# A change to a kernel

A Trainium2 kernel in raw Bass. Each change is traced through the code before it is run; then its result is given, and at the end why.

## The kernel

This version passes the check below. Parts that the changes do not touch are left out, as marked.

~~~python
from contextlib import ExitStack
import concourse.bass as bass
from concourse import mybir
F32 = mybir.dt.float32
F32R = mybir.dt.float32r
I32 = mybir.dt.int32
ALU = mybir.AluOpType
ACT = mybir.ActivationFunctionType
AX_X = mybir.AxisListType.X
P = 128
BATCH, SEQ, C = 32, 64, 256
HEADS = 16
D = C // HEADS
F = 4 * C
TILES = 4
GTOK = TILES * P
GROUPS = BATCH * SEQ // GTOK
BT = P // SEQ
BG = TILES * BT
NT = GROUPS * TILES
CK = C // P
HC = HEADS // CK
FJ = F // P
PAIRS = HEADS // 2
ROWS = 4
R = P // ROWS
SCALE = float(D) ** -0.5
EPS = 1e-6
MASKED = -1.0e30
DOWN_LAG = 3
WCH = 1024
QK_AT, V_AT = 0, CK * 2 * C
W1_AT = V_AT + CK * C
W2_AT = W1_AT + CK * 2 * F
W_COLS = W2_AT + FJ * C
W_STARTS = (0, WCH, *range(W1_AT, W_COLS, WCH))
W_ENDS = W_STARTS[1:] + (W_COLS,)
W_CHUNKS = len(W_STARTS)
W_LO_DVE = (7,)
SCALE_B, SHIFT_B, NORM_W, MLP_B1 = 0, CK, 2 * CK, 3 * CK
VEC_COLS = 3 * CK + 2 * FJ
def block_kernel(nc, x, cond_t, mask, weights, proj_w, mod_w, vecs, rows, out):
    x_v = x.rearrange("(g t p) c -> g p t c", g=GROUPS, t=TILES)
    out_v = out.rearrange("(n p) c -> n p c", p=P)
    with ExitStack() as ctx:
        def sb(name, shape, dt=F32):
            return ctx.enter_context(nc.sbuf_tensor(name, shape, dt))
        def ps(name, shape):
            return ctx.enter_context(nc.psum_tensor(name, shape, F32))
        def sem(name):
            return ctx.enter_context(nc.semaphore(name))
        w_hi = sb("w_hi", [P, W_COLS], F32R)
        w_lo = sb("w_lo", [P, W_COLS], F32R)
        w_raw = sb("w_raw", [P, 2, WCH])
        w_pr = sb("w_pr", [P, CK, C])
        vec = sb("vec", [P, VEC_COLS])
# ... lines 57 to 81 left out
        x_inv = sb("x_inv", [P, TILES])
        x1 = sb("x1", [P, TILES, C])
        x1_nrm = sb("x1_nrm", [P, TILES, C])
        x1_ssq = sb("x1_ssq", [P, TILES])
        x1_pow = sb("x1_pow", [P, TILES])
        x1_inv = sb("x1_inv", [P, TILES])
        y = sb("y", [P, TILES, C])
        h_full = sb("h_full", [P, CK, GTOK])
        h1_hi = sb("h1_hi", [P, CK, GTOK], F32R)
        h1_lo = sb("h1_lo", [P, CK, GTOK], F32R)
        h2_hi = sb("h2_hi", [P, CK, GTOK], F32R)
        h2_lo = sb("h2_lo", [P, CK, GTOK], F32R)
        q_eo = sb("q_eo", [P, CK, BG, 2, SEQ])
        k_t = sb("k_t", [P, CK, GTOK])
        s_max = sb("s_max", [P, ROWS, BT * CK])
        m_hl = sb("m_hl", [P, ROWS, R], F32R)
        m_t = sb("m_t", [P, P], F32R)
        p_t = sb("p_t", [P, 2, ROWS, CK, 2, SEQ])
        v_m = sb("v_m", [P, TILES, PAIRS, 4, D])
        ones_m = sb("ones_m", [P, 4, D])
        sum_inv = sb("sum_inv", [P, BT, CK, SEQ])
        o_t = sb("o_t", [P, CK, P])
        gate = sb("gate", [P, 2, GTOK])
        half_b1 = sb("half_b1", [P, FJ])
        g_hi = sb("g_hi", [P, FJ, GTOK], F32R)
        g_lo = sb("g_lo", [P, FJ, GTOK], F32R)
        gate_tanh = w_raw[:, :, 0:GTOK]
        cond_tanh = y[:, 0, 0:CK * BATCH].rearrange("p (k b) -> p k b", k=CK)
        table_warm = y[:, 1, 0:1]
        mod_sb = p_t[:, 1].rearrange("p r c h q -> p (r c h q)").rearrange("p (s k n) -> p s k n", s=2, k=CK)
        ps_a = ps("ps_a", [P, ROWS, 512])
        ps_c = ps("ps_c", [P, 2, 512])
        ps_m = ps("ps_m", [P, 2, 512])
        wqk = [w[:, QK_AT:V_AT].rearrange("p (k n) -> p k n", k=CK) for w in (w_hi, w_lo)]
        wv = [w[:, V_AT:W1_AT].rearrange("p (k n) -> p k n", k=CK) for w in (w_hi, w_lo)]
        w1 = [w[:, W1_AT:W2_AT].rearrange("p (k n) -> p k n", k=CK) for w in (w_hi, w_lo)]
        w2 = [w[:, W2_AT:W_COLS].rearrange("p (j n) -> p j n", j=FJ) for w in (w_hi, w_lo)]
        h1, h2, g_t = (h1_hi, h1_lo), (h2_hi, h2_lo), (g_hi, g_lo)
        ps_o = ps_c[:, :, 0:P].rearrange("p b (c q) -> p b c q", c=CK)
        ps_sum = ps_c[:, :, P:2 * P].rearrange("p b (c q) -> p b c q", c=CK)
        ps_proj = ps_c[:, 0, 2 * P:2 * P + C]
        ps_max = ps_a[:, 0, 2 * P:3 * P]
        PARTS = ((0, 0), (0, 1), (1, 0))
        vec_loaded, rows_loaded, cond_loaded = sem("vec_loaded"), sem("rows_loaded"), sem("cond_loaded")
        mask_loaded, mod_loaded = sem("mask_loaded"), sem("mod_loaded")
        w_loaded = [sem("w_loaded_even"), sem("w_loaded_odd")]
        w_hi_done = sem("w_hi_done")
        w_lo_dve, w_lo_pool = sem("w_lo_dve"), sem("w_lo_pool")
        ident_ready, consts_ready = sem("ident_ready"), sem("consts_ready")
        consts_built, mask_step, mod_step = sem("consts_built"), sem("mask_step"), sem("mod_step")
        exp_tab_done, exp_tab_ready = sem("exp_tab_done"), sem("exp_tab_ready")
        cond_silu, mod_done, heads_ready = sem("cond_silu"), sem("mod_done"), sem("heads_ready")
        zeroed = sem("zeroed")
# ... lines 135 to 142 left out
        st_done, exp_done = sem("st_done"), sem("exp_done")
        v_done, v_copied = sem("v_done"), sem("v_copied")
        pv_done = sem("pv_done")
        sum_inverted, o_done = sem("sum_inverted"), sem("o_done")
# ... lines 147 to 158 left out
        block = ctx.enter_context(nc.Block())
        is0 = lambda g: isinstance(g, int) and g == 0
        def wait_w_lo(eng, s):
            if s in W_LO_DVE:
                eng.wait_ge(w_lo_dve, W_LO_DVE.index(s) + 1)
            else:
                eng.wait_ge(w_lo_pool, s + 1 - sum(v <= s for v in W_LO_DVE))
        last_banks = [ps_a[:, 2, 0:C], ps_a[:, 3, 0:C], ps_c[:, 0, 0:C], ps_c[:, 1, 0:C]]
        def v_bank(g, t):
            return (ps_m[:, t // 2] if is0(g) else ps_a[:, 2 + t // 2])[:, (t % 2) * C:(t % 2 + 1) * C]
        def k_bank(g, c):
            return ps_m[:, c, :] if g == 1 else ps_a[:, 2 + c, :]
        def row_tile(r):
            return slice(r * R, (r + 1) * R)
        @block.sync
        def _(sp):
            def load_x(g):
                if not is0(g):
                    sp.wait_ge(x_normed, TILES * g)
                    sp.wait_ge(x_biased, TILES * g)
                src = x_v[g] if isinstance(g, int) else x_v[bass.ds(g, 1)].rearrange("a p t c -> (a p) t c")
                sp.dma_start(x_in[:], src).then_inc(x_loaded, 16)
            def load_w(s):
                if s >= 2:
                    wait_w_lo(sp, s - 2)
                at, end = W_STARTS[s], W_ENDS[s]
                sp.dma_start(w_raw[:, s % 2, 0:end - at], weights[:, at:end]).then_inc(w_loaded[s % 2], 16)
            load_x(0)
            sp.dma_start(vec[:], vecs).then_inc(vec_loaded, 16)
# ... lines 188 to 196 left out
            load_x(1)
            for s in range(4, W_CHUNKS):
                load_w(s)
            def store_y(g):
                for t in range(TILES):
                    n = TILES * g + t
                    sp.wait_ge(ps_m_read, n + 2)
                    dst = out_v[n] if isinstance(n, int) else out_v[bass.ds(n, 1)].rearrange("a p c -> (a p) c")
                    sp.dma_start(dst, y[:, t, :]).then_inc(y_free, 16)
            for g in range(1, GROUPS - 1):
# ... lines 207 to 212 left out
        def _(pe):
            def product(dst, lhs, rhs, lhs_at, rhs_at, n):
                for k in range(n):
                    for a, b in PARTS:
                        last = pe.matmul(dst, lhs[a][:, k, lhs_at], rhs[b][:, k, rhs_at],
                                         start=(k == 0 and (a, b) == PARTS[0]),
                                         stop=(k == n - 1 and (a, b) == PARTS[-1]))
                return last
            def keep_warm(n, bank=ps_c):
                for _ in range(n):
                    pe.matmul(bank[:, 1, 3 * P:4 * P], ident[:], ident[:], start=True, stop=True)
            def modulation():
                pe.wait_ge(cond_silu, 1)
                pe.wait_ge(mod_loaded, 16)
                for s in range(2):
                    for m in range(CK):
                        for k in range(CK):
                            last = pe.matmul(ps_m[:, s, m * BATCH:(m + 1) * BATCH],
                                             mod_sb[:, s, k, m * P:(m + 1) * P], cond[:, k, :],
                                             start=(k == 0), stop=(k == CK - 1))
                    last.then_inc(mod_done, 1)
            def exp_table():
                pe.wait_ge(mask_step, 5)
                for b in range(BT):
                    rows_ = slice(b * SEQ, (b + 1) * SEQ)
                    mine = ident[0:BATCH, 0:BATCH].rearrange("s (n b) -> s b n", b=BT)[:, b, :]
                    pe.matmul(ps_c[rows_, 0, 0:NT], mask_bias[0:BATCH, :], mine, start=True, stop=True)
                    last = pe.matmul(ps_c[rows_, 0, NT:2 * NT], seq_scale[0:BATCH, :].broadcast_to([BATCH, SEQ]), mine,
                                     start=True, stop=True)
                last.then_inc(exp_tab_done, 1)
            def x_transposed(g, bank=ps_a):
                if bank is ps_m:
                    pe.wait_ge(v_copied, TILES)
                elif not is0(g):
                    pe.wait_ge(exp_done, TILES * g)
                for t in range(TILES):
                    pe.wait_ge(x_normed, TILES * g + t + 1)
                    for c in range(CK):
                        last = pe.transpose(bank[:, c, t * P:(t + 1) * P], x_nrm[:, t, c * P:(c + 1) * P], ident[:])
                        if t == TILES - 1:
                            last.then_inc(xt_done, 1)
            def k_proj(g, chunks=range(CK)):
                pe.wait_ge(h1_lo_done, CK * g + CK)
                if g == 1:
                    pe.wait_ge(h1_scaled, 2 * CK)
                for c in chunks:
                    product(k_bank(g, c), wqk, h1, slice(C + c * P, C + (c + 1) * P), slice(0, GTOK), CK)\
                        .then_inc(k_done, 1)
            def q_proj(g):
                pe.wait_ge(h1_scaled, CK * g + CK)
                if g == 1:
                    pe.wait_ge(exp_done, TILES)
                for c in range(CK):
                    product(ps_a[:, c, :], wqk, h1, slice(c * P, (c + 1) * P), slice(0, GTOK), CK).then_inc(q_done, 1)
            def v_proj(g, tiles):
                for t in tiles:
                    if is0(g):
                        pe.wait_ge(ps_m_read, 1)
                    else:
                        pe.wait_ge(k_copied, CK * g + t // 2 + 1)
                    product(v_bank(g, t), h1, wv, slice(t * P, (t + 1) * P), slice(0, C), CK).then_inc(v_done, 1)
            def scores(g, t):
                n = TILES * g + t
                if t == 0:
                    pe.wait_ge(q_copied, 2 * CK * (g + 1))
                    pe.wait_ge(k_copied, CK * (g + 1))
                    if not is0(g):
                        pe.wait_ge(v_copied, TILES * (g + 1))
                else:
                    pe.wait_ge(exp_done, n)
                for b in range(BT):
                    for r in range(ROWS):
                        s = r * R + BT * n + b
                        pe.matmul(ps_a[:, r, b * P:(b + 1) * P], ident_r[row_tile(r), s:s + 1].broadcast_to([R, P]),
                                  mask_row[row_tile(r), :].unsqueeze(1).broadcast_to([R, CK, SEQ]),
                                  start=(b == 0), stop=False)
                for c in range(CK):
                    for b in range(BT):
                        for r in range(ROWS):
                            at = slice(t * P + b * SEQ, t * P + (b + 1) * SEQ)
                            last = pe.matmul(ps_a[:, r, b * P + c * SEQ:b * P + (c + 1) * SEQ],
                                             q_eo[row_tile(r), c, BT * t + b].rearrange("p h q -> p (h q)"),
                                             k_t[row_tile(r), c, at], start=False,
                                             stop=(c == CK - 1 and b == BT - 1))
                last.then_inc(s_done, 1)
            def max_transposed(g, t):
                pe.wait_ge(max_split, TILES * g + t + 1)
                pe.transpose(ps_max, m_hl[:].bitcast(F32).rearrange("p r i -> p (r i)"), ident[:]).then_inc(maxt_done, 1)
            def scores_t(g, t):
                pe.wait_ge(maxt_copied, TILES * g + t + 1)
                for c in range(CK):
                    for r in range(ROWS):
                        pe.matmul(ps_a[:, r, 2 * P + c * P:2 * P + (c + 1) * P],
                                  sel[row_tile(r), c].rearrange("p b k -> p (b k)"), m_t[row_tile(r), :],
                                  start=(c == 0), stop=False)
                for c in range(CK):
                    for b in range(BT):
                        for r in range(ROWS):
                            at = slice(t * P + b * SEQ, t * P + (b + 1) * SEQ)
                            last = pe.matmul(ps_a[b * SEQ:(b + 1) * SEQ, r, 2 * P + c * P:2 * P + (c + 1) * P],
                                             k_t[row_tile(r), c, at],
                                             q_eo[row_tile(r), c, BT * t + b].rearrange("p h q -> p (h q)"),
                                             start=False, stop=(c == CK - 1))
                last.then_inc(st_done, 1)
            def p_times_v(g, t):
                n = TILES * g + t
                pe.wait_ge(exp_done, n + 1)
                if is0(n):
                    pe.wait_ge(exp_tab_ready, 1)
                    pe.wait_ge(v_copied, TILES)
                elif t == 0:
                    pe.wait_ge(h2_scaled, CK * g)
                else:
                    pe.wait_ge(o_done, n)
                    pe.wait_ge(x1_done, n)
                for hp in range(2):
                    for r in range(ROWS):
                        for b in range(BT):
                            seq = slice(b * SEQ, (b + 1) * SEQ)
                            pe.matmul(ps_c[row_tile(r), b, P:2 * P],
                                      ones_m[seq, 2 * hp:2 * hp + 2, :].rearrange("p h d -> p (h d)"),
                                      p_t[seq, n % 2, r, :, hp, :], start=(hp == 0), stop=(hp == 1))
                for c in range(CK):
                    for hp in range(2):
                        for r in range(ROWS):
                            for b in range(BT):
                                seq = slice(b * SEQ, (b + 1) * SEQ)
                                last = pe.matmul(ps_c[row_tile(r), b, c * SEQ:(c + 1) * SEQ],
                                                 v_m[seq, t, c * ROWS + r, 2 * hp:2 * hp + 2, :]
                                                 .rearrange("p h d -> p (h d)"),
                                                 p_t[seq, n % 2, r, c, hp, :], start=(hp == 0), stop=(hp == 1))
                last.then_inc(pv_done, 1)
            def projection(g, t):
                n = TILES * g + t
                pe.wait_ge(o_done, n + 1)
                if is0(n):
                    pe.wait_ge(pr_loaded, 16)
                for k in range(CK):
                    last = pe.matmul(ps_proj, o_t[:, k, :], w_pr[:, k, :], start=(k == 0), stop=(k == CK - 1))
                last.then_inc(proj_done, 1)
            def x1_transposed(g):
                pe.wait_ge(x1_normed, TILES * g + TILES)
                pe.wait_ge(x1_done, TILES * g + TILES)
                for c in range(CK):
                    for t in range(TILES):
                        last = pe.transpose(ps_c[:, c, t * P:(t + 1) * P], x1_nrm[:, t, c * P:(c + 1) * P], ident[:])
                    last.then_inc(x1t_done, 1)
            def mlp_gate(m, j, bank=ps_m, ahead=0):
                n = FJ * m + j
                if j == 0:
                    pe.wait_ge(h2_lo_done, CK * m + CK)
                if j <= ahead and bank is ps_m:
                    pe.wait_ge(ps_m_read, TILES * m + 1)
                elif j > ahead:
                    pe.wait_ge(gate_read, n - ahead)
                product(bank[:, 0, :], w1, h2, slice(j * P, (j + 1) * P), slice(0, GTOK), CK).then_inc(gate_done, 1)
            def mlp_up(m, j, bank=ps_m, ahead=0):
                n = FJ * m + j
                if j > ahead:
                    pe.wait_ge(up_read, n - ahead)
                product(bank[:, 1, :], w1, h2, slice(F + j * P, F + (j + 1) * P), slice(0, GTOK), CK)\
                    .then_inc(up_done, 1)
            def mlp_down(m, t, js=range(FJ)):
                n = TILES * m + t
                if js[0] == 0:
                    if t == 0:
                        pe.wait_ge(gate_read, FJ * m + FJ)
                    elif t == 1:
                        pe.wait_ge(up_read, FJ * m + FJ)
                    else:
                        pe.wait_ge(ps_m_read, n)
                for j in js:
                    if t == 0:
                        wait_g(m, j)
                    last = down_chunk(m, t, j, ps_m[:, t % 2, 0:C])
                if js[-1] == FJ - 1:
                    last.then_inc(down_done, 1)
            def wait_g(m, j):
                pe.wait_ge((g_lo_even, g_lo_odd)[j % 2], FJ // 2 * m + j // 2 + 1)
            def down_chunk(m, t, j, dst):
                for a, b in PARTS:
                    last = pe.matmul(dst, g_t[a][:, j, t * P:(t + 1) * P], w2[b][:, j, :],
                                     start=(j == 0 and (a, b) == PARTS[0]), stop=(j == FJ - 1 and (a, b) == PARTS[-1]))
                return last
            def last_mlp(m):
                for step in range(FJ + DOWN_LAG):
                    if step < FJ:
                        mlp_gate(m, step, (ps_a, ps_m)[step % 2], 1)
                        mlp_up(m, step, (ps_a, ps_m)[step % 2], 1)
                    j = step - DOWN_LAG
                    if j >= 0:
                        wait_g(m, j)
                        for t in range(TILES):
                            last = down_chunk(m, t, j, last_banks[t])
                            if j == FJ - 1:
                                last.then_inc(down_done, 1)
            def early(more):
                return 2 if more else 6
            def stage_x(g, m, more):
                for t in range(TILES):
                    mlp_gate(m, 2 * t)
                    max_transposed(g, t)
                    mlp_up(m, 2 * t)
                    scores_t(g, t)
                    if t > 0:
                        projection(g, t - 1)
                    mlp_gate(m, 2 * t + 1)
                    mlp_up(m, 2 * t + 1)
                    if t + 1 < TILES:
                        scores(g, t + 1)
                    elif more:
                        x_transposed(g + 1)
                    p_times_v(g, t)
            def first_group():
                scores(0, 0)
                exp_table()
                for t in range(TILES):
                    max_transposed(0, t)
                    if t == 2:
                        x_transposed(1, ps_m)
                    if t == 3:
                        k_proj(1, (0,))
                    scores_t(0, t)
                    if t > 0:
                        projection(0, t - 1)
                    if t == 3:
                        k_proj(1, (1,))
                    if t + 1 < TILES:
                        scores(0, t + 1)
                    p_times_v(0, t)
                q_proj(1)
                v_proj(1, range(TILES))
                projection(0, TILES - 1)
                scores(1, 0)
                x1_transposed(0)
            def stage_y(g, m, more):
                mlp_down(m, 0)
                projection(g, TILES - 1)
                if more:
                    mlp_down(m, 1)
                    k_proj(g + 1)
                    q_proj(g + 1)
                    x1_transposed(g)
                    mlp_down(m, 2)
                    v_proj(g + 1, range(TILES))
                    mlp_down(m, 3)
                    scores(g + 1, 0)
                else:
                    mlp_down(m, 1)
                    x1_transposed(g)
                    mlp_down(m, 2)
                    mlp_down(m, 3)
            pe.wait_ge(ident_ready, 2)
            keep_warm(10)
            modulation()
            x_transposed(0)
            keep_warm(12)
            wait_w_lo(pe, 0)
            k_proj(0)
            q_proj(0)
            wait_w_lo(pe, 1)
            v_proj(0, range(TILES))
            pe.wait_ge(consts_built, 4)
            pe.wait_ge(mask_step, 3)
            first_group()
            wait_w_lo(pe, W_CHUNKS - 1)
            wait_w_lo(pe, W_CHUNKS - 2)
            for g in range(1, GROUPS - 1):
                stage_x(g, g - 1, True)
                stage_y(g, g - 1, True)
            last = GROUPS - 1
            stage_x(last, last - 1, False)
            stage_y(last, last - 1, False)
            last_mlp(last)
        @block.scalar
        def _(act):
            act.dma_start(cond[:], cond_t).then_inc(cond_loaded, 16)
            act.dma_start(mod_sb, mod_w).then_inc(mod_loaded, 16)
            act.wait_ge(consts_ready, 1)
            act.activation(table_warm[:], neg_half[:, 0:1], ACT.Exp)
            act.wait_ge(cond_loaded, 16)
            act.activation(cond_tanh[:], cond[:], ACT.Tanh, scale=0.5).then_inc(cond_tanh_done, 1)
            def w_split_hi(s):
                act.wait_ge(w_loaded[s % 2], 16 * (s // 2 + 1))
                at, end = W_STARTS[s], W_ENDS[s]
                act.activation(w_hi[:, at:end], w_raw[:, s % 2, 0:end - at], ACT.Copy).then_inc(w_hi_done, 1)
            def x_squares(g):
                act.wait_ge(x_loaded, 16 * g + 16)
                if not is0(g):
                    act.wait_ge(xt_done, CK * g)
                    act.wait_ge(x_inverted, g)
                for t in range(TILES):
                    act.activation(x_nrm[:, t, :], x_in[:, t, :], ACT.Square, scale=1.0 / 16.0,
                                   accum_out=x_ssq[:, t:t + 1]).then_inc(x_squared, 1)
            def x_norms(g, tiles=range(TILES)):
                act.wait_ge(x_inverted, g + 1)
                act.wait_ge(x_squared, TILES * g + TILES)
                for t in tiles:
                    act.activation(x_nrm[:, t, :], x_in[:, t, :], ACT.Copy, scale=x_inv[:, t:t + 1])\
                        .then_inc(x_normed, 1)
            def h1_parts(g):
                if not is0(g):
                    act.wait_ge(v_done, TILES * g)
                for c in range(CK):
                    act.wait_ge(h1_full, CK * g + c + 1)
                    act.activation(h1_hi[:, c, :], h_full[:, c, :], ACT.Copy).then_inc(h1_hi_done, 1)
            def h2_parts(g):
                if not is0(g):
                    act.wait_ge(up_done, FJ * g)
                for c in range(CK):
                    act.wait_ge(h2_full, CK * g + c + 1)
                    act.activation(h2_hi[:, c, :], h_full[:, c, :], ACT.Copy).then_inc(h2_hi_done, 1)
            def k_copy(g):
                for c in range(CK):
                    act.wait_ge(k_done, CK * g + c + 1)
                    act.activation(k_t[:, c, :], k_bank(g, c), ACT.Copy).then_inc(k_copied, 1)
            def q_copy(g):
                if is0(g):
                    act.wait_ge(heads_ready, 2)
                for c in range(CK):
                    act.wait_ge(q_done, CK * g + c + 1)
                    for e in range(2):
                        act.activation(q_eo[:, c, :, e, :], ps_a[:, c, :].rearrange("p (s q) -> p s q", q=SEQ), ACT.Copy,
                                       scale=head_eo[:, e:e + 1]).then_inc(q_copied, 1)
            def v_copy(g):
                if is0(g):
                    act.wait_ge(zeroed, 2)
                for t in range(TILES):
                    act.wait_ge(v_done, TILES * g + t // 2 * 2 + 2)
                    if not is0(g):
                        act.wait_ge(pv_done, TILES * (g - 1) + t + 1)
                    act.activation(v_m[:, t, :, 0:4:3, :], v_bank(g, t).rearrange("p (j h d) -> p j h d", j=PAIRS, h=2),
                                   ACT.Copy).then_inc(v_copied, 1)
            def max_copy(g, t):
                act.wait_ge(maxt_done, TILES * g + t + 1)
                act.activation(m_t[:], ps_max, ACT.Copy).then_inc(maxt_copied, 1)
            def exps(g, t):
                n = TILES * g + t
                act.wait_ge(st_done, n + 1)
                if is0(n):
                    act.wait_ge(exp_tab_ready, 1)
                elif n >= 2:
                    act.wait_ge(pv_done, n - 1)
                act.activation(p_t[:, n % 2].rearrange("p r c h q -> p r (c h q)"), ps_a[:, :, 2 * P:4 * P], ACT.Exp,
                               bias=exp_tab[:, 0, n:n + 1], scale=exp_tab[:, 1, n:n + 1]).then_inc(exp_done, 1)
            def x1_squares(g, t):
                n = TILES * g + t
                act.wait_ge(x1_done, n + 1)
                if not is0(g):
                    act.wait_ge(x1t_done, CK * g)
                act.activation(x1_nrm[:, t, :], x1[:, t, :], ACT.Square, scale=1.0 / 16.0,
                               accum_out=x1_ssq[:, t:t + 1]).then_inc(x1_squared, 1)
            def x1_norm(g, t):
                act.wait_ge(x1_inverted, TILES * g + t + 1)
                act.wait_ge(x1_squared, TILES * g + t + 1)
                act.activation(x1_nrm[:, t, :], x1[:, t, :], ACT.Copy, scale=x1_inv[:, t:t + 1])\
                    .then_inc(x1_normed, 1)
            def gate_parts(m, j, bank=ps_m):
                n = FJ * m + j
                act.wait_ge(gate_done, n + 1)
                if j >= 2:
                    act.wait_ge((g_lo_even, g_lo_odd)[j % 2], FJ // 2 * m + j // 2)
                act.activation(gate_tanh[:, j % 2, :], bank[:, 0, :], ACT.Tanh, bias=half_b1[:, j:j + 1], scale=0.5)
                act.activation(gate[:, j % 2, :], bank[:, 0, :], ACT.Identity, bias=half_b1[:, j:j + 1], scale=0.5)\
                    .then_inc(gate_read, 1)
            def g_first(m, j):
                n = FJ * m + j
                act.wait_ge(g_done, n + 1)
                act.activation(g_hi[:, j, :], gate[:, j % 2, :], ACT.Copy).then_inc(g_hi_done, 1)
            def stage_x(g, m, more):
                for t in range(TILES):
                    max_copy(g, t)
                    gate_parts(m, 2 * t)
                    if t > 0:
                        g_first(m, 2 * t - 1)
                    if t == 2 or t == 3:
                        x1_norm(g, t - 2)
                    exps(g, t)
                    gate_parts(m, 2 * t + 1)
                    if t > 0:
                        x1_squares(g, t - 1)
                    g_first(m, 2 * t)
                    if more and t == 1:
                        x_squares(g + 1)
                    if more and t == 2:
                        x_norms(g + 1)
                g_first(m, FJ - 1)
                x1_norm(g, TILES - 2)
            def first_group():
                max_copy(0, 0)
                exps(0, 0)
                w_split_hi(4)
                max_copy(0, 1)
                exps(0, 1)
                x_norms(1)
                max_copy(0, 2)
                x1_squares(0, 0)
                exps(0, 2)
                x1_norm(0, 0)
                w_split_hi(5)
                max_copy(0, 3)
                x1_squares(0, 1)
                h1_parts(1)
                exps(0, 3)
                x1_norm(0, 1)
                k_copy(1)
                x1_squares(0, 2)
                w_split_hi(6)
                x1_norm(0, 2)
                q_copy(1)
                v_copy(1)
                x1_squares(0, 3)
                w_split_hi(7)
                x1_norm(0, 3)
                h2_parts(0)
            def stage_y(g, more):
                if more:
                    h1_parts(g + 1)
                x1_squares(g, TILES - 1)
                x1_norm(g, TILES - 1)
                if more:
                    k_copy(g + 1)
                    q_copy(g + 1)
                h2_parts(g)
                if more:
                    v_copy(g + 1)
            x_squares(0)
            x_norms(0)
            w_split_hi(0)
            w_split_hi(1)
            h1_parts(0)
            w_split_hi(2)
            k_copy(0)
            q_copy(0)
            v_copy(0)
            w_split_hi(3)
            x_squares(1)
            first_group()
            act.wait_ge(half_b1_ready, 1)
            for g in range(1, GROUPS - 1):
                stage_x(g, g - 1, True)
# ... lines 654 to 657 left out
            for j in range(FJ):
                if j > 0:
                    g_first(last, j - 1)
                gate_parts(last, j, (ps_a, ps_m)[j % 2])
            g_first(last, FJ - 1)
        @block.gpsimd
        def _(pool):
# ... lines 665 to 669 left out
            def x_power(g):
                if not is0(g):
                    pool.wait_ge(x_inverted, g)
                pool.wait_ge(x_squared, TILES * g + TILES)
                pool.tensor_tensor(x_pow[:], x_ssq[:], neg_half[:], ALU.pow).then_inc(x_powed, 1)
            def x_bias(g):
                pool.wait_ge(x_loaded, 16 * g + 16)
                if not is0(g):
                    pool.wait_ge(x1_done, TILES * g)
                for t in range(TILES):
                    pool.tensor_tensor(x_res[:, t, :], x_in[:, t, :], proj_b[:], ALU.add).then_inc(x_biased, 1)
            def x1_power(g, t):
                n = TILES * g + t
                pool.wait_ge(x1_squared, n + 1)
                if not is0(g):
                    pool.wait_ge(x1_inverted, n - TILES + 1)
                pool.tensor_tensor(x1_pow[:, t:t + 1], x1_ssq[:, t:t + 1], neg_half[:, t:t + 1], ALU.pow)\
                    .then_inc(x1_powed, 1)
            def y_bias(g, t):
                n = TILES * g + t
                pool.wait_ge(x1_done, n + 1)
                pool.wait_ge(y_free, 16 * TILES * g + 16)
                pool.tensor_tensor(y[:, t, :], x1[:, t, :], mlp_b2[:], ALU.add).then_inc(y_biased, 1)
            def g_second(m, j):
                pool.wait_ge(g_hi_done, FJ * m + j + 1)
                pool.tensor_tensor(g_lo[:, j, :], gate[:, j % 2, :], g_hi[:, j, :].bitcast(F32), ALU.subtract)\
                    .then_inc((g_lo_even, g_lo_odd)[j % 2], 1)
            def w_split_lo(s):
                pool.wait_ge(w_hi_done, s + 1)
                cols = slice(W_STARTS[s], W_ENDS[s])
                raw = w_raw[:, s % 2, 0:W_ENDS[s] - W_STARTS[s]]
                pool.tensor_tensor(w_lo[:, cols], raw, w_hi[:, cols].bitcast(F32), ALU.subtract)\
                    .then_inc(w_lo_pool, 1)
            def stage_x(g, m, more):
                for t in range(TILES):
                    y_bias(m, t)
                    if t > 0:
                        g_second(m, 2 * t - 1)
                    if t > 0:
                        x1_power(g, t - 1)
                    if more and t == 2:
                        x_power(g + 1)
                    g_second(m, 2 * t)
                g_second(m, FJ - 1)
            def first_group():
                x_power(1)
                w_split_lo(3)
                w_split_lo(4)
                x1_power(0, 0)
                w_split_lo(5)
                x1_power(0, 1)
                w_split_lo(6)
                x1_power(0, 2)
                x1_power(0, 3)
                x_bias(1)
            def stage_y(g, more):
                x1_power(g, TILES - 1)
                if more:
                    x_bias(g + 1)
            pool.wait_ge(consts_ready, 1)
            x_power(0)
            w_split_lo(0)
            w_split_lo(1)
            pool.wait_ge(rows_loaded, 16)
            x_bias(0)
            w_split_lo(2)
            first_group()
            for g in range(1, GROUPS - 1):
                stage_x(g, g - 1, True)
                stage_y(g, True)
            last = GROUPS - 1
            stage_x(last, last - 1, False)
            stage_y(last, False)
            for t in range(TILES):
                y_bias(last, t)
        @block.vector
        def _(dve):
            dve.memset(v_m[:], 0.0).then_inc(zeroed, 1)
            dve.memset(m_hl[:].bitcast(F32), 0.0).then_inc(zeroed, 1)
            dve.memset(ones_m[:], 0.0).then_inc(zeroed, 1)
            dve.wait_ge(ident_ready, 2)
            def heads_and_rows():
# ... lines 752 to 768 left out
                last.then_inc(consts_built, 1)
            def masks():
                dve.wait_ge(mask_loaded, 16 * ROWS)
                dve.tensor_scalar(mask_is[:], mask_raw[:], 0, None, ALU.is_equal).then_inc(mask_step, 1)
                dve.wait_ge(mask_step, 1)
                dve.tensor_reduce(all_masked[:], mask_is[:], AX_X, ALU.min).then_inc(mask_step, 1)
                dve.tensor_scalar(mask_row[:], mask_is[:], MASKED, None, ALU.mult).then_inc(mask_step, 1)
                dve.wait_ge(mask_step, 3)
                dve.tensor_scalar(seq_scale[:], all_masked[:], -SCALE, SCALE, ALU.mult, ALU.add).then_inc(mask_step, 1)
                dve.tensor_scalar(mask_bias[:], mask_is[:], all_masked[:, 0:1], MASKED, ALU.subtract, ALU.mult)\
                    .then_inc(mask_step, 1)
            def exp_table():
                dve.wait_ge(exp_tab_done, 1)
                dve.tensor_copy(exp_tab[:].rearrange("p w n -> p (w n)"), ps_c[:, 0, 0:2 * NT]).then_inc(exp_tab_ready, 1)
            def w_split_lo(s):
                dve.wait_ge(w_hi_done, s + 1)
                cols = slice(W_STARTS[s], W_ENDS[s])
                raw = w_raw[:, s % 2, 0:W_ENDS[s] - W_STARTS[s]]
                dve.tensor_tensor(w_lo[:, cols], raw, w_hi[:, cols].bitcast(F32), ALU.subtract)\
                    .then_inc(w_lo_dve, 1)
            def cond_silu_():
                dve.wait_ge(cond_tanh_done, 1)
                dve.scalar_tensor_tensor(out=cond[:], in0=cond_tanh[:], scalar=1.0, in1=cond[:], op0=ALU.add,
                                         op1=ALU.mult).then_inc(mod_step, 1)
                dve.wait_ge(mod_step, 1)
                dve.tensor_scalar(cond[:], cond[:], 0.5, None, ALU.mult).then_inc(cond_silu, 1)
            def modulation():
                dve.wait_ge(vec_loaded, 16)
                dve.wait_ge(mod_done, 2)
                for m in range(CK):
                    cols = slice(m * BATCH, (m + 1) * BATCH)
                    dve.tensor_scalar(scale_w[:, m, :], ps_m[:, 0, cols], vec[:, SCALE_B + m:SCALE_B + m + 1], 1.0,
                                      ALU.add, ALU.add).then_inc(mod_step, 1)
                    dve.tensor_scalar(shift[:, m, :], ps_m[:, 1, cols], vec[:, SHIFT_B + m:SHIFT_B + m + 1], None,
                                      ALU.add).then_inc(mod_step, 1)
                dve.wait_ge(mod_step, 2 * CK + 1)
                dve.tensor_scalar(scale_w[:], scale_w[:], 0.1, 10.0, ALU.max, ALU.min).then_inc(mod_step, 1)
                dve.wait_ge(mod_step, 2 * CK + 2)
                for m in range(CK):
                    dve.tensor_scalar(scale_w[:, m, :], scale_w[:, m, :], vec[:, NORM_W + m:NORM_W + m + 1], None,
                                      ALU.mult).then_inc(ps_m_read if m == 0 else mod_step, 1)
                dve.wait_ge(ps_m_read, 1)
                dve.wait_ge(mod_step, 3 * CK + 1)
            def by_seq(table, g, c):
                return table[:, c, bass.ds(BG * g, BG)].unsqueeze(2).broadcast_to([P, BG, SEQ])
# ... lines 814 to 823 left out
            def adaln_second(g, hi, hi_done, lo, lo_done):
                for c in range(CK):
                    dve.wait_ge(hi_done, CK * g + c + 1)
                    dve.tensor_tensor(lo[:, c, :], h_full[:, c, :], hi[:, c, :].bitcast(F32), ALU.subtract)\
                        .then_inc(lo_done, 1)
            def adaln1(g, bank=ps_a):
                if isinstance(g, int) and g < 2:
                    pass
                else:
                    dve.wait_ge(h2_lo_done, CK * (g - 1))
                adaln(g, bank, xt_done, h1_scaled, h1_full)
            def h1_second(g):
                adaln_second(g, h1_hi, h1_hi_done, h1_lo, h1_lo_done)
            def adaln2(g, more):
                if more:
                    dve.wait_ge(h1_lo_done, CK * (g + 2))
                adaln(g, ps_c, x1t_done, h2_scaled, h2_full)
            def h2_second(g):
                adaln_second(g, h2_hi, h2_hi_done, h2_lo, h2_lo_done)
            def scores_max(g, t):
                n = TILES * g + t
                dve.wait_ge(s_done, n + 1)
                dve.tensor_reduce(s_max[:], ps_a[:, :, 0:2 * P].rearrange("p r (a k) -> p r a k", k=SEQ), AX_X, ALU.max)\
                    .then_inc(max_done, 1)
                dve.wait_ge(max_done, n + 1)
                dve.tensor_copy(m_hl[:, :, 0:BT * CK], s_max[:]).then_inc(max_hi, 1)
                dve.wait_ge(max_hi, n + 1)
                dve.tensor_tensor(m_hl[:, :, BT * CK:2 * BT * CK], s_max[:], m_hl[:, :, 0:BT * CK].bitcast(F32),
                                  ALU.subtract).then_inc(max_split, 1)
            def normalise_o(g, t):
                n = TILES * g + t
                dve.wait_ge(pv_done, n + 1)
                dve.reciprocal(sum_inv[:], ps_sum).then_inc(sum_inverted, 1)
                dve.wait_ge(sum_inverted, n + 1)
                if not is0(n):
                    dve.wait_ge(proj_done, n)
                dve.tensor_tensor(o_t[:].rearrange("p c (b q) -> p b c q", b=BT), ps_o, sum_inv[:], ALU.mult)\
                    .then_inc(o_done, 1)
            def x1_add(g, t):
                n = TILES * g + t
                dve.wait_ge(proj_done, n + 1)
                dve.wait_ge(x_biased, n + 1)
                if not is0(g):
                    dve.wait_ge(y_biased, n - TILES + 1)
                dve.tensor_tensor(x1[:, t, :], ps_proj, x_res[:, t, :], ALU.add).then_inc(x1_done, 1)
            def x_clamp(g):
                if not is0(g):
                    dve.wait_ge(x_normed, TILES * g)
                dve.wait_ge(x_powed, g + 1)
                dve.tensor_scalar(x_inv[:], x_pow[:], 1.0 / EPS, None, ALU.min).then_inc(x_inverted, 1)
            def x1_clamp(g, t):
                n = TILES * g + t
                if not is0(g):
                    dve.wait_ge(x1_normed, n - TILES + 1)
                dve.wait_ge(x1_powed, n + 1)
                dve.tensor_scalar(x1_inv[:, t:t + 1], x1_pow[:, t:t + 1], 1.0 / EPS, None, ALU.min)\
                    .then_inc(x1_inverted, 1)
            def gate_up(m, j, bank=ps_m):
                n = FJ * m + j
                dve.wait_ge(up_done, n + 1)
                dve.wait_ge(gate_read, n + 1)
                dve.scalar_tensor_tensor(out=gate[:, j % 2, :], in0=bank[:, 1, :],
                                         scalar=vec[:, MLP_B1 + FJ + j:MLP_B1 + FJ + j + 1], in1=gate[:, j % 2, :],
                                         op0=ALU.add, op1=ALU.mult).then_inc(up_read, 1)
            def gated(m, j):
                n = FJ * m + j
                dve.wait_ge(up_read, n + 1)
                dve.scalar_tensor_tensor(out=gate[:, j % 2, :], in0=gate_tanh[:, j % 2, :], scalar=1.0,
                                         in1=gate[:, j % 2, :], op0=ALU.add, op1=ALU.mult).then_inc(g_done, 1)
            def g_second(m, j):
                dve.wait_ge(g_hi_done, FJ * m + j + 1)
                dve.tensor_tensor(g_lo[:, j, :], gate[:, j % 2, :], g_hi[:, j, :].bitcast(F32), ALU.subtract)\
                    .then_inc((g_lo_even, g_lo_odd)[j % 2], 1)
            def y_add(m, t, bank=None):
                n = TILES * m + t
                dve.wait_ge(down_done, n + 1)
                dve.wait_ge(y_biased, n + 1)
                dve.tensor_tensor(y[:, t, :], ps_m[:, t % 2, 0:C] if bank is None else bank, y[:, t, :], ALU.add).then_inc(ps_m_read, 1)
            def stage_x(g, m, more):
                for t in range(TILES):
                    gate_up(m, 2 * t)
                    if t > 0:
                        x1_add(g, t - 1)
                    gated(m, 2 * t)
                    gate_up(m, 2 * t + 1)
                    if t + 1 < TILES:
                        scores_max(g, t + 1)
                    normalise_o(g, t)
                    gated(m, 2 * t + 1)
                    if t > 0:
                        x1_clamp(g, t - 1)
                    if more and t == 2:
                        x_clamp(g + 1)
            def first_group():
                scores_max(0, 0)
                exp_table()
                scores_max(0, 1)
                normalise_o(0, 0)
                x_clamp(1)
                x1_add(0, 0)
                scores_max(0, 2)
                normalise_o(0, 1)
                x1_clamp(0, 0)
                adaln1(1, ps_m)
                x1_add(0, 1)
                scores_max(0, 3)
                normalise_o(0, 2)
                h1_second(1)
                x1_clamp(0, 1)
                x1_add(0, 2)
                normalise_o(0, 3)
                x1_clamp(0, 2)
                x1_add(0, 3)
                w_split_lo(7)
                x1_clamp(0, 3)
                adaln2(0, True)
                scores_max(1, 0)
                h2_second(0)
            def stage_y(g, m, more):
                if more:
                    adaln1(g + 1)
                x1_add(g, TILES - 1)
                if more:
                    h1_second(g + 1)
                x1_clamp(g, TILES - 1)
                y_add(m, 0)
                if more:
                    y_add(m, 1)
                adaln2(g, more)
                if not more:
                    y_add(m, 1)
                h2_second(g)
                y_add(m, 2)
                y_add(m, 3)
                if more:
                    scores_max(g + 1, 0)
            heads_and_rows()
            cond_silu_()
            x_clamp(0)
            modulation()
            masks()
            adaln1(0)
            h1_second(0)
            dve.tensor_scalar(half_b1[:], vec[:, MLP_B1:MLP_B1 + FJ], 0.5, None, ALU.mult).then_inc(half_b1_ready, 1)
            first_group()
            for g in range(1, GROUPS - 1):
                stage_x(g, g - 1, True)
                stage_y(g, g - 1, True)
            last = GROUPS - 1
            stage_x(last, last - 1, False)
            stage_y(last, last - 1, False)
            for j in range(FJ):
                gate_up(last, j, (ps_a, ps_m)[j % 2])
                gated(last, j)
                g_second(last, j)
            for t in range(TILES):
                y_add(last, t, last_banks[t])
def kernel(x, cond_1024, mask_BxS_ik0, L0_cond_norm_w, L0_cond_scale_w, L0_cond_scale_b, L0_cond_shift_w,
           L0_cond_shift_b, L0_cond_qkv_w, L0_cond_proj_w, L0_cond_proj_b, L0_cond_mlp_w1, L0_cond_mlp_b1,
           L0_cond_mlp_w2, L0_cond_mlp_b2):
    import numpy as np
    import concourse.bacc as bacc
    from concourse.bass_utils import run_bass_kernel_spmd
    def by_input(w):
        w = np.asarray(w)
        return w.T.reshape(-1, P, w.shape[0]).transpose(1, 0, 2).reshape(P, -1)
    def columns(v):
        return np.asarray(v).reshape(-1, P).T
    qkv = np.asarray(L0_cond_qkv_w)
    arrays = {
# ... lines 994 to 1005 left out
    for name, a in arrays.items():
        arrays[name] = np.ascontiguousarray(a)
        args[name] = nc.dram_tensor(name, a.shape, mybir.dt.from_np(a.dtype), kind="ExternalInput").ap()
    args["out"] = nc.dram_tensor("out", (BATCH * SEQ, C), F32, kind="ExternalOutput").ap()
# ... lines 1010 to 1013 left out
~~~

## The check

Each version is built for the chip and then run in the instruction-level simulator with its race detector on. The run must end, and the outputs must be finite and agree with the reference within bounds. A version can fail by a data race, a semaphore race, a deadlock, NaN or inf, wrong values, a read of memory that it has not written, or a refusal by the build. The simulator fills memory that was never written with NaN and refuses most reads of bytes that still belong to an earlier tile.

## Change 1, to the kernel above

~~~diff
--- before.py
+++ after.py
@@ -105,7 +105,7 @@
         half_b1 = sb("half_b1", [P, FJ])
         g_hi = sb("g_hi", [P, FJ, GTOK], F32R)
         g_lo = sb("g_lo", [P, FJ, GTOK], F32R)
-        gate_tanh = w_raw[:, :, 0:GTOK]
+        gate_tanh = sb("gate_tanh", [P, 2, GTOK])
         cond_tanh = y[:, 0, 0:CK * BATCH].rearrange("p (k b) -> p k b", k=CK)
         table_warm = y[:, 1, 0:1]
         mod_sb = p_t[:, 1].rearrange("p r c h q -> p (r c h q)").rearrange("p (s k n) -> p s k n", s=2, k=CK)
@@ -426,25 +426,31 @@
             def first_group():
                 scores(0, 0)
                 exp_table()
+                pe.wait_ge(v_copied, TILES)
+                keep_warm(6, ps_m)
                 for t in range(TILES):
                     max_transposed(0, t)
-                    if t == 2:
-                        x_transposed(1, ps_m)
-                    if t == 3:
-                        k_proj(1, (0,))
                     scores_t(0, t)
-                    if t > 0:
+                    if t == 0:
+                        keep_warm(5, ps_m)
+                    else:
                         projection(0, t - 1)
                     if t == 3:
                         k_proj(1, (1,))
                     if t + 1 < TILES:
                         scores(0, t + 1)
                     p_times_v(0, t)
+                    if t == 0:
+                        keep_warm(4, ps_m)
+                    if t == 1:
+                        x_transposed(1, ps_m)
+                    if t == 2:
+                        k_proj(1, (0,))
                 q_proj(1)
+                projection(0, TILES - 1)
                 v_proj(1, range(TILES))
-                projection(0, TILES - 1)
+                x1_transposed(0)
                 scores(1, 0)
-                x1_transposed(0)
             def stage_y(g, m, more):
                 mlp_down(m, 0)
                 projection(g, TILES - 1)
@@ -466,7 +472,7 @@
             keep_warm(10)
             modulation()
             x_transposed(0)
-            keep_warm(12)
+            keep_warm(28)
             wait_w_lo(pe, 0)
             k_proj(0)
             q_proj(0)
@@ -475,10 +481,12 @@
             pe.wait_ge(consts_built, 4)
             pe.wait_ge(mask_step, 3)
             first_group()
-            wait_w_lo(pe, W_CHUNKS - 1)
-            wait_w_lo(pe, W_CHUNKS - 2)
+            wait_w_lo(pe, W_CHUNKS - 3)
             for g in range(1, GROUPS - 1):
                 stage_x(g, g - 1, True)
+                if g == 1:
+                    wait_w_lo(pe, W_CHUNKS - 2)
+                    wait_w_lo(pe, W_CHUNKS - 1)
                 stage_y(g, g - 1, True)
             last = GROUPS - 1
             stage_x(last, last - 1, False)
@@ -496,12 +504,12 @@
                 act.wait_ge(w_loaded[s % 2], 16 * (s // 2 + 1))
                 at, end = W_STARTS[s], W_ENDS[s]
                 act.activation(w_hi[:, at:end], w_raw[:, s % 2, 0:end - at], ACT.Copy).then_inc(w_hi_done, 1)
-            def x_squares(g):
+            def x_squares(g, tiles=range(TILES)):
                 act.wait_ge(x_loaded, 16 * g + 16)
                 if not is0(g):
                     act.wait_ge(xt_done, CK * g)
                     act.wait_ge(x_inverted, g)
-                for t in range(TILES):
+                for t in tiles:
                     act.activation(x_nrm[:, t, :], x_in[:, t, :], ACT.Square, scale=1.0 / 16.0,
                                    accum_out=x_ssq[:, t:t + 1]).then_inc(x_squared, 1)
             def x_norms(g, tiles=range(TILES)):
@@ -585,17 +593,17 @@
                     gate_parts(m, 2 * t)
                     if t > 0:
                         g_first(m, 2 * t - 1)
-                    if t == 2 or t == 3:
+                    if t > 1:
                         x1_norm(g, t - 2)
                     exps(g, t)
                     gate_parts(m, 2 * t + 1)
                     if t > 0:
                         x1_squares(g, t - 1)
                     g_first(m, 2 * t)
-                    if more and t == 1:
-                        x_squares(g + 1)
-                    if more and t == 2:
-                        x_norms(g + 1)
+                    if more and t < 2:
+                        x_squares(g + 1, (2 * t, 2 * t + 1))
+                    if more and t > 1:
+                        x_norms(g + 1, (2 * t - 4, 2 * t - 3))
                 g_first(m, FJ - 1)
                 x1_norm(g, TILES - 2)
             def first_group():
@@ -606,25 +614,25 @@
                 exps(0, 1)
                 x_norms(1)
                 max_copy(0, 2)
+                exps(0, 2)
                 x1_squares(0, 0)
-                exps(0, 2)
-                x1_norm(0, 0)
                 w_split_hi(5)
                 max_copy(0, 3)
+                x1_norm(0, 0)
                 x1_squares(0, 1)
+                exps(0, 3)
                 h1_parts(1)
-                exps(0, 3)
                 x1_norm(0, 1)
+                x1_squares(0, 2)
                 k_copy(1)
-                x1_squares(0, 2)
-                w_split_hi(6)
                 x1_norm(0, 2)
                 q_copy(1)
+                x1_squares(0, 3)
+                x1_norm(0, 3)
                 v_copy(1)
-                x1_squares(0, 3)
+                h2_parts(0)
+                w_split_hi(6)
                 w_split_hi(7)
-                x1_norm(0, 3)
-                h2_parts(0)
             def stage_y(g, more):
                 if more:
                     h1_parts(g + 1)
@@ -710,7 +718,6 @@
                     if more and t == 2:
                         x_power(g + 1)
                     g_second(m, 2 * t)
-                g_second(m, FJ - 1)
             def first_group():
                 x_power(1)
                 w_split_lo(3)
@@ -718,10 +725,10 @@
                 x1_power(0, 0)
                 w_split_lo(5)
                 x1_power(0, 1)
-                w_split_lo(6)
                 x1_power(0, 2)
                 x1_power(0, 3)
                 x_bias(1)
+                w_split_lo(6)
             def stage_y(g, more):
                 x1_power(g, TILES - 1)
                 if more:
@@ -908,12 +915,16 @@
                     gate_up(m, 2 * t + 1)
                     if t + 1 < TILES:
                         scores_max(g, t + 1)
-                    normalise_o(g, t)
-                    gated(m, 2 * t + 1)
+                        normalise_o(g, t)
+                        gated(m, 2 * t + 1)
+                    else:
+                        gated(m, 2 * t + 1)
+                        normalise_o(g, t)
                     if t > 0:
                         x1_clamp(g, t - 1)
                     if more and t == 2:
                         x_clamp(g + 1)
+                g_second(m, FJ - 1)
             def first_group():
                 scores_max(0, 0)
                 exp_table()
@@ -924,21 +935,21 @@
                 scores_max(0, 2)
                 normalise_o(0, 1)
                 x1_clamp(0, 0)
-                adaln1(1, ps_m)
                 x1_add(0, 1)
                 scores_max(0, 3)
+                adaln1(1, ps_m)
                 normalise_o(0, 2)
+                x1_clamp(0, 1)
                 h1_second(1)
-                x1_clamp(0, 1)
                 x1_add(0, 2)
+                x1_clamp(0, 2)
                 normalise_o(0, 3)
-                x1_clamp(0, 2)
                 x1_add(0, 3)
-                w_split_lo(7)
                 x1_clamp(0, 3)
                 adaln2(0, True)
+                h2_second(0)
                 scores_max(1, 0)
-                h2_second(0)
+                w_split_lo(7)
             def stage_y(g, m, more):
                 if more:
                     adaln1(g + 1)
@@ -961,9 +972,9 @@
             cond_silu_()
             x_clamp(0)
             modulation()
-            masks()
             adaln1(0)
             h1_second(0)
+            masks()
             dve.tensor_scalar(half_b1[:], vec[:, MLP_B1:MLP_B1 + FJ], 0.5, None, ALU.mult).then_inc(half_b1_ready, 1)
             first_group()
             for g in range(1, GROUPS - 1):
~~~

### Trace

1. The diff, hunk by hunk.
 - `gate_tanh` gets its own SBUF tensor, 2*512*4 = 4096 bytes per partition, instead of aliasing `w_raw`.
 - PE `first_group`: new wait `v_copied >= 4`, `keep_warm` into `ps_m[:, 1, 384:512]`; `x_transposed(1, ps_m)` moves to the end of t=1, `k_proj(1,(0,))` to the end of t=2; the tail becomes q_proj, projection, v_proj, x1_transposed, scores(1,0).
 - PE start: `keep_warm(28)`; the waits for chunks 6 and 7 move behind `stage_x(1)`, chunk 5 stays before it.
 - ACT: x_squares and x_norms of g+1 split over t; first_group reordered; `w_split_hi(6)`, `(7)` last.
 - Pool: `g_second(m, FJ-1)` removed from stage_x; `w_split_lo(6)` last.
 - DVE: `g_second(m, FJ-1)` added; normalise_o/gated swapped at t=3; first_group reordered; `masks` after `h1_second(0)`.

2. SBUF space. W_COLS: V_AT=1024, W1_AT=1536, W2_AT=5632, W_COLS=7680. w_hi and w_lo take 61440, w_raw 8192, w_pr 2048, x1, x1_nrm, y 12288, h_full, h1 and h2 20480, q_eo 8192 (2*8*2*64*4), k_t 4096, m_hl and m_t 1024, p_t 8192, v_m 4*8*4*16*4=8192, ones_m 256, sum_inv 1024, o_t 1024, gate 4096, g 32768. The sum is about 173.3 KB; left-out lines hold x_in, x_nrm, x_res (12288), cond, exp_tab, ident, rows, masks and others. That gives near 186 KB plus several KB, against about 208 KiB. With 4096 more it appears to fit, though the hidden tensors prevent an exact total.

3. Chunks: W_STARTS = 0, 1024, 1536, 2560, 3584, 4608, 5632, 6656, so W_CHUNKS = 8. Chunks 2..5 are w1, 6 and 7 are w2. `wait_w_lo(pe, 5)` is w_lo_pool >= 6, covering 0..5. Stage_x(1) uses only w1. w2 is first read in `mlp_down` of stage_y, behind the waits on 6 and 7 (w_lo_pool >= 7, w_lo_dve >= 1). Closed. w_hi of the same chunks precedes w_lo through w_hi_done.

4. w_raw reads: ACT's gate_tanh no longer writes it, so late w_split_lo(6)/(7) cannot conflict. load_w(6) waits for chunk 4's lo and load_w(7) for chunk 5's. No cycle: w_split_lo(5) needs w_split_hi(5), which sits in ACT before max_copy(0,3).

5. PE: `v_copied >= 4` before keep_warm. v_bank(0,t) is ps_m[:, t//2], read by v_copy(0). ACT v_copy(0) needs v_done and zeroed only; no cycle. The modulation read of ps_m precedes ps_m_read >= 1, which v_proj waited for. keep_warm writes land in bank 1 with nobody reading. Then keep_warm after t=0 is in PE order before x_transposed(1, ps_m). Reader of ps_m after that is adaln1(1) on xt_done. k_proj(1) bank 1 waits h1_scaled >= 4. Nothing else is in bank 1 between that keep_warm and this k_proj(1). Closed. exp_table writes ps_c bank 0 rows, with startup keep_warm in ps_c bank 1: PE only.

6. keep_warm(28) follows x_transposed(0), ps_c bank 1, no other engine. Closed.

7. x_transposed(1) at the end of t=1 needs x_normed >= 8: ACT x_norms(1) precedes max_copy(0,2) and follows exps(0,1). It needs x_inverted >= 2: DVE x_clamp(1) after normalise_o(0,0), before x1_add(0,0). Normalise_o(0,0) waits pv_done 1, PE p_times_v(0,0). PE at t=1: max_transposed, scores_t(0,1), projection(0,0), scores(0,2) waits exp_done 2. Fine. x_power(1) on Pool comes first. PE p_times_v(0,1) waits x1_done >= 1 (n=1) and o_done 1: DVE x1_add(0,0) precedes scores_max(0,2). Fine.

8. k_proj(1,(0,)) at the end of t=2 waits h1_lo_done >= 4 and h1_scaled >= 4. DVE: scores_max(0,3) needs s_done 4, scores(0,3) issued in PE t=2 before p_times_v(0,2); it waits exp_done >= 3, ACT exps(0,2) after max_copy(0,2). Then adaln1(1): xt_done ready; normalise_o(0,2) needs pv_done 3, PE p_times_v(0,2), which waits o_done 2, x1_done 2 (x1_add(0,1) before scores_max(0,3), needing proj_done 2: projection(0,1) at t=2). Then x1_clamp(0,1), then h1_second(1).

9. x1_clamp(0,1) waits x1_powed >= 2, which needs x1_squared >= 2: ACT `x1_squares(0,1)`. ACT order: exps(0,2), x1_squares(0,0), w_split_hi(5), `max_copy(0,3)`, x1_norm(0,0), x1_squares(0,1), exps(0,3), h1_parts(1). max_copy(0,3) waits `maxt_done >= 4`, signalled by PE `max_transposed(0,3)`, the first instruction of PE t=3. PE reaches t=3 only after `k_proj(1,(0,))` at the end of t=2, whose `pe.wait_ge(h1_lo_done, CK*1 + CK)` = 4.

10. Is h1_lo_done 4 reachable? It comes from DVE h1_second(1), behind x1_clamp(0,1) and also waiting `h1_hi_done >= 3, 4`. h1_hi_done comes from ACT `h1_parts(1)`, which sits after max_copy(0,3) and after exps(0,3). exps(0,3) waits `st_done >= 4` from scores_t(0,3), PE t=3. So PE waits for h1_lo_done, DVE for x1_powed 2, Pool for x1_squared 2, ACT for maxt_done 4, PE. A closed cycle.

11. Could counts be satisfied otherwise? h1_lo_done before this is 2, from h1_second(0): one increment per c. The k_proj signature calls the wait unconditionally for any chunks. x1_squared stands at 1 since only x1_squares(0,0) has run. In the old code k_proj(1,(0,)) came after max_transposed(0,3) in t=3, and ACT h1_parts(1) preceded exps(0,3); there max_copy(0,3) could complete. Here, `if t == 2: k_proj(1, (0,))` stands at the end of the t=2 body, before `max_transposed(0, 3)`. Queues are in program order at waits, so nothing slips past. The left-out lines hold adaln and semaphore declarations, none of which can signal maxt_done, since it is incremented in max_transposed.

12. Remaining places. Pool's g_second moved to DVE: g_lo_odd for j=7 is now incremented by DVE while j=1,3,5 are from Pool; DVE's g_hi_done 8 wait follows ACT g_first(7), itself behind g_done 8. ACT's gate_parts(7) waited g_lo_odd for j=5, so the increments are ordered before. DVE first_group's adaln2(0) needs h1_lo_done 4, issued earlier. masks after h1_second(0) is before PE's mask_step wait; no cycle, since PE k_proj(0) does not need masks.

13. Forecast: the cycle of steps 9 and 10 holds on every schedule and lies in the first group, before any output store. The possible space shortage of step 2 is the only competitor and looks unlikely. The kernel should hang with PE at h1_lo_done >= 4 and ACT at maxt_done >= 4.

Verdict before the run: it deadlocks (chance of passing: 3 in 100).

### Result

The version deadlocked.

~~~text
DeadlockException: Deadlock detected!
simulate(): machine quiescent with 12 timeline(s) still parked — deadlock:
  Core 0: PL waits for ACT, ACT waits for PE, PE waits for DVE, DVE waits for PL.
  Core 0: PL is stuck at I-3681 (TensorTensor, kernel.py:694): x1_squared (Sem154) is 1 and must be >= 2. ACT I-3172 (Activation, kernel.py:571) would add 1, but comes 3 instructions after I-3167, where ACT is stuck; 14 more instructions would add to it.
  Core 0: ACT is stuck at I-3167 (Activation, kernel.py:556): maxt_done (Sem142) is 3 and must be >= 4. PE I-623 (Matmult, kernel.py:300) would add 1, but comes 7 instructions after I-615, where PE is stuck; 12 more instructions would add to it.
  Core 0: PE is stuck at I-615 (EventSemaphore, just before kernel.py:217): h1_lo_done (Sem133) is 2 and must be >= 4. DVE I-3958 (TensorTensor, kernel.py:834) would add 1, but comes 1 instru
~~~

## Trying a fix

Steps 9 and 10 found it: ACT at maxt_done 3 of 4, PE at h1_lo_done 2 of 4, Pool at x1_squared 1 of 2; DVE's entry is cut. Both x1_squares(0, 1) and h1_parts(1) must precede max_copy(0, 3); reordering ACT keeps PE's earlier k_proj.

~~~diff
--- before.py
+++ after.py
@@ -618,9 +618,9 @@
                 x1_squares(0, 0)
                 w_split_hi(5)
-                max_copy(0, 3)
                 x1_norm(0, 0)
                 x1_squares(0, 1)
+                h1_parts(1)
+                max_copy(0, 3)
                 exps(0, 3)
-                h1_parts(1)
                 x1_norm(0, 1)
                 x1_squares(0, 2)
~~~

ACT can now finish x1_squares(0, 1) and h1_parts(1) from work that PE issues before k_proj(1, (0,)): x_transposed(1, ps_m), scores(0, 3) and projection(0, 1); DVE also needs p_times_v(0, 2), issued before it too. Pool and DVE then raise h1_lo_done to 4, and PE reaches max_transposed(0, 3). No count or allocation changes. A fault further on, hidden by the early stop, remains possible, chiefly where g_second moved to DVE or in the left-out loads, but the printed waits appear closed. Chance of passing: 85 in 100.

The patched version passed the check.

The patched version ended and passed, which confirms the forecast; it was not run on a chip. The cure is real and keeps PE's hoist of `k_proj`. It gives up `exps(0, 3)` ahead of `h1_parts(1)`. "Both ... must precede" is too strong: `x1_squares(0, 1)` has to move only while DVE keeps `x1_clamp(0, 1)` before `h1_second(1)`; with those two swapped, moving `h1_parts(1)` alone would break the printed cycle (not run). No run tested either move alone.

## Why change 1 failed

An engine's own stream is held at its wait, so an increment behind that wait cannot help to satisfy it. The messages show it: ACT's increment of `x1_squared` comes after the instruction that waits for `maxt_done`, and PE's increment of `maxt_done` comes after its wait for `h1_lo_done`. Before the change, PE issued `max_transposed(0, 3)` ahead of `k_proj(1, (0,))`, and ACT ran `h1_parts(1)` before `exps(0, 3)`. The Trainium skill's debugging page lists an unsatisfiable set of semaphore waits as a cause of hangs, so a chip would hang too (not run).

The trace in hindsight. Steps 9 and 10 decided it and hold. Step 11 rightly added that no other printed increment could satisfy the counts.

The printed tensors of step 2 recount to 173312 bytes; its remainder rested on left-out shapes and an estimate. The result settles that doubt, because the build let the program reach the simulator. Step 8 names only the `xt_done` wait of the unprinted `adaln`; any other wait there, and the increments of `h1_full` on which the try relies, are in left-out lines. The failing run did not reach the hand-over of `g_second(m, FJ - 1)` in step 12; the patched version keeps it and passed.

To carry over. When a reordering puts a wait ahead of other work in an engine's stream, list the increments that then stand behind the wait, and check that no other engine needs one of them, directly or through a third engine, before it can satisfy the wait.
